# A change to a kernel

A Trainium2 kernel in Tile for eight cores. Each change is traced through the code before it is run; then its result is given, and at the end why.

## The inputs

From the reference program:

~~~python
kernel_name = 'mk_conv_attn_hybrid_d2_conv_nchw128_cc7736'
~~~

The reference program's inputs, by name, type and shape, before any split over the cores:

~~~text
x: bfloat16 [32, 128, 32, 32]
L0_conv_weight: bfloat16 [128, 128, 3, 3]
L0_conv_bias: bfloat16 [128]
L1_attn_ln_weight: bfloat16 [128]
L1_attn_ln_bias: bfloat16 [128]
L1_ffn_router_w: bfloat16 [128, 8]
L1_ffn_router_b: bfloat16 [8]
L1_ffn_expert_w: bfloat16 [8, 128, 128]
L1_ffn_expert_b: bfloat16 [8, 128]
~~~

## The kernel

This version passes the check below.

~~~python
import math
from contextlib import nullcontext
from concourse import bass, mybir
from concourse.libnrt import CoreAddress, get_dma_mask_from_physical
from concourse.masks import make_identity
from concourse.replica_groups import logical_to_physical_core_id
ACTF = mybir.ActivationFunctionType
ALU = mybir.AluOpType
AX = mybir.AxisListType
F32 = mybir.dt.float32
BF16 = mybir.dt.bfloat16
LN2 = math.log(2.0)
PSB = {"S": 2, "pa": 2, "c": 1, "m": 1}
def input_shard_spec():
    return {"x": (("core_a", "core_b", "hbm"), None, None, None)}
def kernel(tc, ins, outs):
    nc = tc.nc
    PE, ACT, DVE, POOL, SP = nc.tensor, nc.scalar, nc.vector, nc.gpsimd, nc.sync
    NI = 4
    out = outs[0]
    out_v = out[:, :, :, :].rearrange("(r i) c h w -> i c r (h w)", i=NI)
    def bc(ap, shape):
        return ap.broadcast_to(shape)
    with (
        tc.sbuf_pool(name="const", bufs=1) as cp,
        tc.sbuf_pool(name="big", bufs=2) as bp,
        tc.sbuf_pool(name="mid", bufs=2) as mp,
        tc.sbuf_pool(name="small", bufs=3) as sp,
        tc.tile_pool(name="dram", bufs=4, space=bass.MemoryType.DRAM) as dp,
        tc.psum_pool(name="ps", bufs=1) as pp,
    ):
        ACT.preload_act_table_set("natural_log_exp_and_others")
        xr = cp.tile([128, NI, 1024], BF16, name="xr")
        def load_x(i):
            SP.dma_start(out=xr[:, i, :], in_=ins["x"][i].rearrange("c h w -> c (h w)"))
        load_x(0)
        wf = cp.tile([128, 128, 9], BF16, name="wf")
        ACT.dma_start(out=wf[:], in_=ins["L0_conv_weight"][:, :, :, :].rearrange("f c i j -> f c (i j)"))
        ident = cp.tile([128, 128], BF16, name="ident")
        make_identity(nc, ident[:])
        grp = cp.tile([128, 128], F32, name="grp")
        POOL.memset(grp[:], 0.25)
        g3 = grp[:].rearrange("p (a b) -> p a b", b=4)
        POOL.affine_select(out=g3, in_=g3, compare_op=ALU.is_ge, fill=0.0, base=0, pattern=[[-4, 32], [0, 4]], channel_multiplier=1)
        POOL.affine_select(out=g3, in_=g3, compare_op=ALU.is_ge, fill=0.0, base=3, pattern=[[4, 32], [0, 4]], channel_multiplier=-1)
        cbias = {}
        for v in (1e-5, 18 * LN2, 1e-6):
            t = cp.tile([128, 1], F32, name="c%d" % len(cbias))
            POOL.memset(t[:], float(v))
            cbias[v] = t
        xps = []
        for k in range(2):
            t = cp.tile([128, 3, 34, 32], BF16, name="xp%d" % k)
            DVE.memset(t[:, :, 0, :], 0.0)
            DVE.memset(t[:, :, 33, :], 0.0)
            DVE.memset(t[:, 0, :, 0:1], 0.0)
            DVE.memset(t[:, 2, :, 31:32], 0.0)
            xps.append(t)
        rows = {}
        for nm, key, n in (("cb", "L0_conv_bias", 128), ("lw", "L1_attn_ln_weight", 128), ("lb", "L1_attn_ln_bias", 128), ("rb", "L1_ffn_router_b", 8)):
            t = cp.tile([128, n], BF16, name=nm)
            ACT.dma_start(out=t[:], in_=ins[key][:].unsqueeze(0).broadcast_to([128, n]))
            rows[nm] = t
        for i in range(1, NI):
            load_x(i)
        we = cp.tile([128, 8, 128], BF16, name="we")
        ACT.dma_start(out=we[:], in_=ins["L1_ffn_expert_w"][:, :, :].rearrange("e d c -> d e c"))
        rw = cp.tile([128, 8], BF16, name="rw")
        ACT.dma_start(out=rw[:], in_=ins["L1_ffn_router_w"][:, :])
        evs = []
        for k in range(2):
            t = cp.tile([128, 7, 1024], BF16, name="ev%d" % k)
            (DVE if k else POOL).memset(t[:], 0.0)
            evs.append(t)
        gcount = [0]
        st = [dict(parts=[]) for _ in range(NI)]
        def group_norm(imgs):
            n = len(imgs)
            gs = sp.tile([128, n, 2, 6], F32, name="gs%d" % n, bufs=1)
            mv = sp.tile([128, n, 2], F32, name="mv%d" % n, bufs=1)
            for k, i in enumerate(imgs):
                for h in range(2):
                    DVE.bn_stats(out=gs[:, k, h, :], in_=xr[:, i, 512 * h : 512 * h + 512])
                DVE.bn_aggr(out=mv[:, k, :], in_=gs[:, k].rearrange("p a b -> p (a b)"))
            sq = sp.tile([128, n], F32, name="sq%d" % n, bufs=1)
            DVE.tensor_tensor(out=sq[:], in0=mv[:, :, 0], in1=mv[:, :, 0], op=ALU.mult)
            DVE.tensor_tensor(out=mv[:, :, 1], in0=mv[:, :, 1], in1=sq[:], op=ALU.add)
            pg = pp.tile([128, n, 2], F32, name="pg", tag="m", bufs=1)
            PE.matmul(pg[:].rearrange("p a b -> p (a b)"), grp[:], mv[:].rearrange("p a b -> p (a b)"))
            gm = sp.tile([128, n, 2], F32, name="gm%d" % n, bufs=1)
            DVE.tensor_copy(out=gm[:], in_=pg[:])
            gv = sp.tile([128, n], F32, name="gv%d" % n, bufs=1)
            DVE.tensor_tensor(out=gv[:], in0=gm[:, :, 0], in1=gm[:, :, 0], op=ALU.mult)
            DVE.tensor_tensor(out=gv[:], in0=gm[:, :, 1], in1=gv[:], op=ALU.subtract)
            gl = sp.tile([128, n], F32, name="gl%d" % n, bufs=1)
            ACT.activation(gl[:], gv[:], ACTF.Ln, bias=cbias[1e-5][:])
            gr = sp.tile([128, n], F32, name="gr%d" % n, bufs=1)
            ACT.activation(gr[:], gl[:], ACTF.Exp, scale=-0.5)
            gb = sp.tile([128, n], F32, name="gb%d" % n, bufs=1)
            DVE.scalar_tensor_tensor(out=gb[:], in0=gm[:, :, 0], scalar=-1.0, in1=gr[:], op0=ALU.mult, op1=ALU.mult)
            for k, i in enumerate(imgs):
                st[i].update(gsc=gr[:, k : k + 1], gbi=gb[:, k : k + 1])
        def ln_stats(src, n, pre):
            bs = sp.tile([128, n, 6], F32, name=pre + "bs")
            mv = sp.tile([128, n, 2], F32, name=pre + "mv")
            for b in range(n):
                DVE.bn_stats(out=bs[:, b, :], in_=src[:, b, :])
                DVE.bn_aggr(out=mv[:, b, :], in_=bs[:, b, :])
            return mv
        def rstd_of(mv, n, eps, pre):
            lv = sp.tile([128, n], F32, name=pre + "lv")
            ACT.activation(lv[:], mv[:, :, 1], ACTF.Ln, bias=cbias[eps][:])
            r = sp.tile([128, n], F32, name=pre + "r")
            ACT.activation(r[:], lv[:], ACTF.Exp, scale=-0.5)
            return r
        def a_conv(i, tag):
            d = st[i]
            xp = xps[i % 2]
            x3 = xr[:, i, :].rearrange("p (h w) -> p h w", w=32)
            for eng, j, o0, i0, n in ((DVE, 1, 0, 0, 32), (POOL, 0, 1, 0, 31), (DVE, 2, 0, 1, 31)):
                last = eng.tensor_scalar(out=xp[:, j, 1:33, o0 : o0 + n], in0=x3[:, :, i0 : i0 + n], scalar1=d["gsc"], scalar2=d["gbi"], op0=ALU.mult, op1=ALU.add)
            t = mp.tile([128, 8, 128], F32, name="t", bufs=3)
            bs = sp.tile([128, 8, 6], F32, name="abs")
            mv = sp.tile([128, 8, 2], F32, name="amv")
            for h in range(2):
                pc = pp.tile([128, 4, 128], F32, name="pc", tag=tag, bufs=PSB[tag])
                for k in range(4):
                    b = 4 * h + k
                    PE.matmul(pc[:, k, :], xr[:, i, 128 * b : 128 * b + 128], ident[:], start=True, stop=False)
                    for tap in (1, 4, 7, 2, 5, 8, 0, 3, 6):
                        ti, tj = divmod(tap, 3)
                        PE.matmul(pc[:, k, :], xp[:, tj, 4 * b + ti : 4 * b + ti + 4, :].rearrange("p a b -> p (a b)"), wt[:, tap, :], start=False, stop=(tap == 6))
                DVE.tensor_tensor(out=t[:, 4 * h : 4 * h + 4, :], in0=pc[:], in1=bc(rows["cb"][:].unsqueeze(1), [128, 4, 128]), op=ALU.add)
                for b in range(4 * h, 4 * h + 4):
                    DVE.bn_stats(out=bs[:, b, :], in_=t[:, b, :])
                    DVE.bn_aggr(out=mv[:, b, :], in_=bs[:, b, :])
            d.update(t=t, mv=mv)
            return last
        def a_chain(i):
            d = st[i]
            t, mv = d["t"], d["mv"]
            lv = sp.tile([128, 2, 8], F32, name="alv")
            DVE.tensor_scalar(out=lv[:, 0, :], in0=mv[:, :, 1], scalar1=1e-5, scalar2=None, op0=ALU.add)
            DVE.scalar_tensor_tensor(out=lv[:, 1, :], in0=lv[:, 0, :], scalar=1e-24 / 128, in1=mv[:, :, 1], op0=ALU.mult, op1=ALU.max)
            lq = sp.tile([128, 2, 8], F32, name="alq")
            ACT.activation(lq[:], lv[:], ACTF.Ln, scale=2.0**36)
            rs = sp.tile([128, 2, 8], F32, name="ars")
            ACT.activation(rs[:], lq[:], ACTF.Exp, scale=-0.5, bias=cbias[18 * LN2][:])
            rstd, xs = rs[:, 0, :], rs[:, 1, :]
            nmu = sp.tile([128, 8], F32, name="nmu")
            DVE.tensor_scalar(out=nmu[:], in0=mv[:, :, 0], scalar1=-1.0, scalar2=None, op0=ALU.mult)
            xb = sp.tile([128, 8], F32, name="xb")
            DVE.tensor_tensor(out=xb[:], in0=nmu[:], in1=xs, op=ALU.mult)
            xn = mp.tile([128, 8, 128], BF16, name="xn", bufs=1)
            z = mp.tile([128, 8, 128], BF16, name="z")
            zab = mp.tile([128, 8, 2, 128], BF16, name="zab")
            for b in range(5, 8):
                ACT.activation(xn[:, b, :], t[:, b, :], ACTF.Identity, scale=xs[:, b : b + 1], bias=xb[:, b : b + 1])
            for b in range(5):
                DVE.tensor_scalar(out=xn[:, b, :], in0=t[:, b, :], scalar1=mv[:, b, 0:1], scalar2=xs[:, b : b + 1], op0=ALU.subtract, op1=ALU.mult)
            pt = pp.tile([128, 8, 128], BF16, name="pt", tag="S", bufs=2)
            for b in range(8):
                PE.transpose(pt[:, b, :], xn[:, b, :], ident[:])
            xnT = mp.tile([128, 1024], BF16, name="xnT")
            ACT.copy(xnT[:], pt[:].rearrange("p a b -> p (a b)"))
            nM = sp.tile([128, 8], F32, name="nM")
            DVE.tensor_tensor(out=nM[:], in0=xs, in1=xs, op=ALU.mult)
            DVE.scalar_tensor_tensor(out=nM[:], in0=nM[:], scalar=-2.0, in1=mv[:, :, 1], op0=ALU.mult, op1=ALU.mult)
            eM = sp.tile([128, 2, 8], F32, name="eM")
            ACT.activation(eM[:, 0, :], nM[:], ACTF.Exp, scale=-1.0)
            ACT.activation(eM[:, 1, :], nM[:], ACTF.Exp, scale=1.0)
            rA = sp.tile([128, 8], F32, name="rA")
            DVE.tensor_tensor(out=rA[:], in0=rstd, in1=eM[:, 0, :], op=ALU.mult)
            for b in range(8):
                POOL.tensor_scalar(out=z[:, b, :], in0=t[:, b, :], scalar1=nmu[:, b : b + 1], scalar2=rstd[:, b : b + 1], op0=ALU.add, op1=ALU.mult)
            for b in range(8):
                POOL.tensor_scalar(out=zab[:, b, 0, :], in0=t[:, b, :], scalar1=nmu[:, b : b + 1], scalar2=rA[:, b : b + 1], op0=ALU.add, op1=ALU.mult)
            POOL.tensor_tensor(out=t[:], in0=t[:], in1=bc(rows["lb"][:].unsqueeze(1), [128, 8, 128]), op=ALU.add)
            d.update(xnT=xnT, nM=nM, eM=eM, z=z, zab=zab, tb=t)
        def stage_b(i):
            d = st[i]
            E = bp.tile([128, 8, 1024], BF16, name="E")
            rsum = sp.tile([128, 8], F32, name="rsum")
            ri = sp.tile([128, 8], F32, name="ri")
            xnT = d["xnT"]
            for m in range(8):
                ps = pp.tile([128, 1024], F32, name="ps", tag="S", bufs=2)
                for h in range(2):
                    PE.matmul(ps[:, 512 * h : 512 * h + 512], xnT[:, 128 * m : 128 * m + 128], xnT[:, 512 * h : 512 * h + 512])
                ACT.activation(E[:, m, :], ps[:], ACTF.Exp, scale=2.0 / 128, bias=d["nM"][:, m : m + 1], accum_out=rsum[:, m : m + 1])
                if m % 2 == 1:
                    DVE.reciprocal(out=ri[:, m - 1 : m + 1], in_=rsum[:, m - 1 : m + 1])
                    for b in (m - 1, m):
                        DVE.tensor_scalar(out=d["zab"][:, b, 1, :], in0=d["z"][:, b, :], scalar1=ri[:, b : b + 1], scalar2=-0.1, op0=ALU.mult, op1=ALU.mult)
            sA = sp.tile([128, 8], F32, name="sA")
            DVE.scalar_tensor_tensor(out=sA[:], in0=ri[:], scalar=-0.1, in1=d["eM"][:, 1, :], op0=ALU.mult, op1=ALU.mult)
            d.update(E=E, sA=sA)
        def c_av(i, b0, n):
            d = st[i]
            E, z, zab, sA = d["E"], d["z"], d["zab"], d["sA"]
            u = mp.tile([128, n, 128], F32, name="u%d" % n, tag="u", bufs=1)
            y = mp.tile([128, n, 128], F32, name="y%d" % n, tag="y", bufs=2)
            bs = sp.tile([128, n, 6], F32, name="cbs%d" % n)
            mv = sp.tile([128, n, 2], F32, name="cmv%d" % n)
            for p in range(n // 2):
                pa = pp.tile([128, 2, 2, 128], F32, name="pa", tag="pa", bufs=2)
                for k in range(2):
                    q = 2 * p + k
                    nb = b0 + q
                    for m in range(8):
                        PE.matmul(pa[:, k].rearrange("p a b -> p (a b)"), E[:, m, 128 * nb : 128 * nb + 128], zab[:, m].rearrange("p a b -> p (a b)"), start=(m == 0), stop=False)
                    PE.matmul(pa[:, k, 1, :], ident[:], z[:, nb, :], start=False, stop=True)
                    ACT.activation(u[:, q, :], pa[:, k, 0, :], ACTF.Copy, scale=sA[:, nb : nb + 1])
                yl = DVE.tensor_tensor(out=y[:, 2 * p : 2 * p + 2, :], in0=pa[:, :, 1, :], in1=u[:, 2 * p : 2 * p + 2, :], op=ALU.add)
                for q in (2 * p, 2 * p + 1):
                    DVE.bn_stats(out=bs[:, q, :], in_=y[:, q, :])
                    DVE.bn_aggr(out=mv[:, q, :], in_=bs[:, q, :])
            d["parts"].append(dict(b0=b0, n=n, y=y, mv=mv))
            return yl
        def c_chain(i, part, dma=True):
            d = st[i]
            pd = d["parts"][part]
            b0, n, y, mv = pd["b0"], pd["n"], pd["y"], pd["mv"]
            r2 = rstd_of(mv, n, 1e-6, "c%d" % n)
            nb2 = sp.tile([128, n], F32, name="nb2%d" % n)
            DVE.scalar_tensor_tensor(out=nb2[:], in0=mv[:, :, 0], scalar=-1.0, in1=r2[:], op0=ALU.mult, op1=ALU.mult)
            o = mp.tile([128, n, 128], BF16, name="o%d" % n, tag="o", bufs=2)
            t2b = mp.tile([128, n, 128], BF16, name="t2b%d" % n, tag="t2b", bufs=1)
            bs = sp.tile([128, n, 6], F32, name="ebs%d" % n)
            mv3 = sp.tile([128, n, 2], F32, name="emv%d" % n)
            w = min(n, 4)
            for h in range(n // w):
                sl = slice(w * h, w * h + w)
                for b in range(w * h, w * h + w):
                    ACT.activation(o[:, b, :], y[:, b, :], ACTF.Identity, scale=r2[:, b : b + 1], bias=nb2[:, b : b + 1])
                DVE.tensor_tensor(out=o[:, sl, :], in0=o[:, sl, :], in1=bc(rows["lw"][:].unsqueeze(1), [128, w, 128]), op=ALU.mult)
                DVE.tensor_tensor(out=t2b[:, sl, :], in0=o[:, sl, :], in1=d["tb"][:, b0 + w * h : b0 + w * h + w, :], op=ALU.add)
                for b in range(w * h, w * h + w):
                    DVE.bn_stats(out=bs[:, b, :], in_=t2b[:, b, :])
                    DVE.bn_aggr(out=mv3[:, b, :], in_=bs[:, b, :])
            r3 = rstd_of(mv3, n, 1e-5, "e%d" % n)
            pt = pp.tile([128, n, 128], BF16, name="pt2", tag="m", bufs=1)
            for b in range(n):
                PE.transpose(pt[:, b, :], t2b[:, b, :], ident[:])
            t2T = mp.tile([128, n, 128], BF16, name="t2T%d" % n, tag="t2T")
            ACT.copy(t2T[:], pt[:])
            pl = pp.tile([128, n, 8], F32, name="pl", tag="m", bufs=1)
            for b in range(n):
                PE.matmul(pl[:, b, :], t2T[:, b, :], rwh[:], start=True, stop=False)
                PE.matmul(pl[:, b, :], t2T[:, b, :], rwl[:], start=False, stop=True)
            S8 = [128, n, 8]
            r3b = bc(r3[:].unsqueeze(2), S8)
            l = sp.tile(S8, F32, name="l%d" % n)
            for b in range(n):
                DVE.scalar_tensor_tensor(out=l[:, b, :], in0=pl[:, b, :], scalar=r3[:, b : b + 1], in1=rbt[:], op0=ALU.mult, op1=ALU.add)
            mx = sp.tile(S8, F32, name="mx%d" % n)
            for b in range(n):
                DVE.max(out=mx[:, b, :], in_=l[:, b, :])
            dl = sp.tile([128, n, 9], F32, name="dl%d" % n)
            DVE.tensor_tensor(out=dl[:, :, 0:8], in0=l[:], in1=bc(mx[:, :, 0:1], S8), op=ALU.subtract)
            DVE.tensor_tensor(out=dl[:, :, 8:9], in0=mx[:, :, 1:2], in1=mx[:, :, 0:1], op=ALU.subtract)
            el = sp.tile([128, n, 9], F32, name="el%d" % n)
            ACT.activation(el[:], dl[:], ACTF.Exp)
            k1 = sp.tile(S8, F32, name="k1%d" % n)
            DVE.tensor_tensor(out=k1[:], in0=l[:], in1=bc(mx[:, :, 1:2], S8), op=ALU.is_ge)
            den = sp.tile([128, n, 1], F32, name="den%d" % n)
            DVE.tensor_scalar(out=den[:], in0=el[:, :, 8:9], scalar1=1.0, scalar2=None, op0=ALU.add)
            DVE.reciprocal(out=den[:], in_=den[:])
            DVE.tensor_tensor(out=k1[:], in0=k1[:], in1=el[:, :, 0:8], op=ALU.mult)
            g = sp.tile([128, 2, 8, 8], BF16, name="g%d" % n, bufs=2)
            if n < 8:
                POOL.memset(g[:], 0.0)
            DVE.tensor_tensor(out=k1[:], in0=k1[:], in1=bc(den[:], S8), op=ALU.mult)
            DVE.tensor_tensor(out=g[:, 0, :n, :], in0=k1[:], in1=r3b, op=ALU.mult)
            DVE.tensor_copy(out=g[:, 1, :n, :], in_=k1[:])
            pgt = pp.tile([128, 128], BF16, name="pgt", tag="m", bufs=1)
            PE.transpose(pgt[:], g[:].rearrange("p a b e -> p (a b e)"), ident[:])
            gT = sp.tile([128, 128], BF16, name="gT")
            gl = DVE.tensor_copy(out=gT[:], in_=pgt[:])
            gbc = bp.tile([128, 8, n, 128], BF16, name="gbc%d" % n, tag="gbc")
            if dma:
                gd = dp.tile([8, n, 128], BF16, name="gd%d" % n)
                SP.dma_start(out=gd[:, :, :].rearrange("e b t -> b e t"), in_=gT[0 : 8 * n, :])
                for h in range(2):
                    gl = SP.dma_start(out=gbc[:, 4 * h : 4 * h + 4].rearrange("p a b t -> p (a b t)"), in_=gd[4 * h : 4 * h + 4, :, :].rearrange("e b t -> (e b t)").unsqueeze(0).broadcast_to([128, 4 * n * 128]))
            pd.update(g=g, gT=gT, gbc=gbc, t2T=t2T, dma=dma)
            return gl
        def gather(ev, ob, N):
            with tc.collective(replica_groups=[list(range(8))], shared_outs=[ev[:]], sems=1, alternate_barrier_sems=True) as cc:
                for arm in tc.SwitchCoreId([mybir.EngineType.Pool], n=256):
                    r = arm.logical % 8
                    base = arm.logical - r
                    phys = [logical_to_physical_core_id(base + k, arm.node_id_4) for k in range(8)]
                    masks = [get_dma_mask_from_physical(phys[k], phys[0]) for k in range(8)]
                    if r == 0:
                        cc.wait_entry_barrier(synchronizes=[ev[:]])
                        cc.wait_inc(cc.sems[0], sum(bin(m).count("1") for m in masks[1:]), acquire=[ev[:]], expected_ns=4000)
                    else:
                        dst = CoreAddress.from_physical(phys[0])
                        cc.remote_dma(ev[:, r - 1, :N], ob[:], remote_sem=cc.sems[0], pid=dst.pnc, routing_id=dst.rid, dma_engine_mask=masks[r])
        def stage_d(i, part, ptag="c", zg_after=None, out_after=None):
            pd = st[i]["parts"][part]
            b0, n, gbc, gT, g = pd["b0"], pd["n"], pd["gbc"], pd["gT"], pd["g"]
            t2T = pd["t2T"][:].rearrange("p a b -> p (a b)")
            N = 128 * n
            gb = gbc[:].rearrange("p e b t -> p e (b t)")
            w = min(N, 512)
            with tc.issue_after(zg_after.ins) if zg_after is not None else nullcontext():
                for e in range(0, 8, 2):
                    if not pd["dma"]:
                        pb = pp.tile([128, 2, N], F32, name="pb", tag="S", bufs=2)
                        for k in range(2):
                            for b in range(n):
                                PE.matmul(pb[:, k, 128 * b : 128 * b + 128], bc(g[:, 0, b, e + k : e + k + 1], [128, 128]), ident[:])
                        DVE.tensor_tensor(out=gb[:, e, :], in0=pb[:, 0, :], in1=t2T, op=ALU.mult)
                        ACT.copy(gb[:, e + 1, :], pb[:, 1, :])
                        DVE.tensor_tensor(out=gb[:, e + 1, :], in0=t2T, in1=gb[:, e + 1, :], op=ALU.mult)
                    elif e == 6:
                        for k in range(2):
                            POOL.tensor_tensor(out=gb[:, e + k, :], in0=t2T, in1=gb[:, e + k, :], op=ALU.mult)
                    else:
                        DVE.tensor_tensor(out=gb[:, e : e + 2, :], in0=bc(t2T.unsqueeze(1), [128, 2, N]), in1=gb[:, e : e + 2, :], op=ALU.mult)
            ob = mp.tile([128, N], BF16, name="ob%d" % n, tag="ob")
            for h in range(N // w):
                pf = pp.tile([128, w], F32, name="pf%d" % w, tag=ptag, bufs=PSB[ptag])
                hs = slice(w * h, w * h + w)
                PE.matmul(pf[:], ident[:], t2T[:, hs], start=True, stop=False, skip_group_check=True)
                for k in range(w // 128):
                    PE.matmul(pf[:, 128 * k : 128 * k + 128], bsel[:, 4 * h + k, :], gT[:], start=False, stop=False, skip_group_check=True)
                for e in range(8):
                    PE.matmul(pf[:], wec[:, e, :], gb[:, e, hs], start=False, stop=(e == 7), skip_group_check=True)
                ACT.copy(ob[:, hs], pf[:])
            cols = slice(128 * b0, 128 * b0 + N)
            ev = evs[gcount[0] % len(evs)]
            gcount[0] += 1
            gather(ev, ob, N)
            with tc.issue_after(out_after.ins) if out_after is not None else nullcontext():
                SP.dma_start(out=out_v[i][:, 0, cols], in_=ob[:])
                SP.dma_start(out=out_v[i][:, 1:8, cols], in_=ev[:, :, :N])
        group_norm([0])
        wt = cp.tile([128, 9, 128], BF16, name="wt")
        for t0 in range(0, 9, 8):
            n = min(8, 9 - t0)
            pw = pp.tile([128, 8, 128], BF16, name="pw", tag="S", bufs=2)
            for k in range(n):
                PE.transpose(pw[:, k, :], wf[:, :, t0 + k], ident[:])
            ACT.copy(wt[:, t0 : t0 + n, :], pw[:, :n, :])
        last = a_conv(0, "pa")
        a_chain(0)
        with tc.issue_after(last.ins):
            group_norm([1, 2, 3])
        stage_b(0)
        a_conv(1, "pa")
        a_chain(1)
        with tc.issue_after(last.ins):
            o128 = cp.tile([128, 128], BF16, name="o128")
            POOL.memset(o128[:], 1.0 / 128)
            wec = cp.tile([128, 8, 128], BF16, name="wec")
            for h in range(2):
                pm = pp.tile([128, 4, 128], F32, name="pm", tag="m", bufs=1)
                PE.matmul(pm[:].rearrange("p a b -> p (a b)"), o128[:], we[:, 4 * h : 4 * h + 4, :].rearrange("p a b -> p (a b)"))
                DVE.tensor_tensor(out=wec[:, 4 * h : 4 * h + 4, :], in0=we[:, 4 * h : 4 * h + 4, :], in1=pm[:], op=ALU.subtract)
            pm = pp.tile([128, 8], F32, name="pm", tag="m", bufs=1)
            PE.matmul(pm[:], o128[:], rw[:])
            rwc = cp.tile([128, 8], F32, name="rwc")
            rwh = cp.tile([128, 8], BF16, name="rwh")
            rwl = cp.tile([128, 8], BF16, name="rwl")
            DVE.tensor_tensor(out=rwc[:], in0=rw[:], in1=pm[:], op=ALU.subtract)
            DVE.tensor_copy(out=rwh[:], in_=rwc[:])
            DVE.tensor_tensor(out=rwl[:], in0=rwc[:], in1=rwh[:], op=ALU.subtract)
            tie = cp.tile([128, 8], F32, name="tie")
            POOL.iota(tie[:], [[1, 8]], base=0, channel_multiplier=0, allow_small_or_imprecise_dtypes=True)
            rbt = cp.tile([128, 8], F32, name="rbt")
            DVE.scalar_tensor_tensor(out=rbt[:], in0=tie[:], scalar=-1e-7, in1=rows["rb"][:], op0=ALU.mult, op1=ALU.add)
            bsel = cp.tile([128, 8, 128], BF16, name="bsel")
            POOL.memset(bsel[:], 0.0)
            for b in range(8):
                SP.dma_start(out=bsel[64 + 8 * b : 72 + 8 * b, b, :], in_=ins["L1_ffn_expert_b"][:, :])
        stage_b(1)
        c_av(0, 0, 8)
        c_chain(0, 0)
        a_conv(2, "c")
        a_chain(2)
        stage_b(2)
        y1 = c_av(1, 0, 8)
        q1 = c_chain(1, 0)
        a_conv(3, "c")
        a_chain(3)
        stage_d(0, 0, zg_after=y1, out_after=q1)
        stage_b(3)
        c_av(2, 0, 8)
        q2 = c_chain(2, 0)
        c_av(3, 0, 4)
        y3 = c_av(3, 4, 4)
        stage_d(1, 0, zg_after=y3, out_after=q2)
        q3 = c_chain(3, 0)
        g3 = c_chain(3, 1, dma=False)
        stage_d(2, 0, zg_after=y3, out_after=q3)
        stage_d(3, 0, "pa", zg_after=g3)
        stage_d(3, 1, "pa")
~~~

## The check

Each version is built for the chip and then run in the instruction-level simulator with its race detector on. The run must end, and the outputs must be finite and agree with the reference within bounds. A version can fail by a data race, a semaphore race, a deadlock, NaN or inf, wrong values, a read of memory that it has not written, or a refusal by the build. The simulator fills memory that was never written with NaN and refuses most reads of bytes that still belong to an earlier tile. Tile gives a tile its slot at its first write; tiles of one tag take their slots in the order in which the code first writes them, while other ready work may be reordered; a deadlock over slots is found when the kernel is built.

## Change 1, to the kernel above

~~~diff
--- before.py
+++ after.py
@@ -10,7 +10,7 @@
 F32 = mybir.dt.float32
 BF16 = mybir.dt.bfloat16
 LN2 = math.log(2.0)
-PSB = {"S": 2, "pa": 2, "c": 1, "m": 1}
+PSB = {"S": 2, "pa": 3, "m": 1}
 def input_shard_spec():
     return {"x": (("core_a", "core_b", "hbm"), None, None, None)}
 def kernel(tc, ins, outs):
@@ -74,29 +74,33 @@
             evs.append(t)
         gcount = [0]
         st = [dict(parts=[]) for _ in range(NI)]
-        def group_norm(imgs):
-            n = len(imgs)
-            gs = sp.tile([128, n, 2, 6], F32, name="gs%d" % n, bufs=1)
-            mv = sp.tile([128, n, 2], F32, name="mv%d" % n, bufs=1)
+        def group_norm(imgs, on_act):
+            n, nm = len(imgs), imgs[0]
+            mv = sp.tile([128, n, 2], F32, name="mv%d" % nm, bufs=1)
             for k, i in enumerate(imgs):
-                for h in range(2):
-                    DVE.bn_stats(out=gs[:, k, h, :], in_=xr[:, i, 512 * h : 512 * h + 512])
-                DVE.bn_aggr(out=mv[:, k, :], in_=gs[:, k].rearrange("p a b -> p (a b)"))
-            sq = sp.tile([128, n], F32, name="sq%d" % n, bufs=1)
-            DVE.tensor_tensor(out=sq[:], in0=mv[:, :, 0], in1=mv[:, :, 0], op=ALU.mult)
-            DVE.tensor_tensor(out=mv[:, :, 1], in0=mv[:, :, 1], in1=sq[:], op=ALU.add)
+                if on_act:
+                    junk = mp.tile([128, 1024], BF16, name="junk", tag="xn", bufs=1)
+                    ACT.activation(junk[:], xr[:, i, :], ACTF.Identity, scale=1.0 / 1024, accum_out=mv[:, k, 0:1])
+                    ACT.activation(junk[:], xr[:, i, :], ACTF.Square, scale=1.0 / 32, accum_out=mv[:, k, 1:2])
+                else:
+                    gs = sp.tile([128, 2, 6], F32, name="gs%d" % nm, bufs=1)
+                    for h in range(2):
+                        DVE.bn_stats(out=gs[:, h, :], in_=xr[:, i, 512 * h : 512 * h + 512])
+                    DVE.bn_aggr(out=mv[:, k, :], in_=gs[:].rearrange("p a b -> p (a b)"))
+                    DVE.scalar_tensor_tensor(out=mv[:, k, 1:2], in0=mv[:, k, 0:1], scalar=mv[:, k, 0:1], in1=mv[:, k, 1:2], op0=ALU.mult, op1=ALU.add)
+            yield
             pg = pp.tile([128, n, 2], F32, name="pg", tag="m", bufs=1)
             PE.matmul(pg[:].rearrange("p a b -> p (a b)"), grp[:], mv[:].rearrange("p a b -> p (a b)"))
-            gm = sp.tile([128, n, 2], F32, name="gm%d" % n, bufs=1)
+            gm = sp.tile([128, n, 2], F32, name="gm%d" % nm, bufs=1)
             DVE.tensor_copy(out=gm[:], in_=pg[:])
-            gv = sp.tile([128, n], F32, name="gv%d" % n, bufs=1)
+            gv = sp.tile([128, n], F32, name="gv%d" % nm, bufs=1)
             DVE.tensor_tensor(out=gv[:], in0=gm[:, :, 0], in1=gm[:, :, 0], op=ALU.mult)
             DVE.tensor_tensor(out=gv[:], in0=gm[:, :, 1], in1=gv[:], op=ALU.subtract)
-            gl = sp.tile([128, n], F32, name="gl%d" % n, bufs=1)
+            gl = sp.tile([128, n], F32, name="gl%d" % nm, bufs=1)
             ACT.activation(gl[:], gv[:], ACTF.Ln, bias=cbias[1e-5][:])
-            gr = sp.tile([128, n], F32, name="gr%d" % n, bufs=1)
+            gr = sp.tile([128, n], F32, name="gr%d" % nm, bufs=1)
             ACT.activation(gr[:], gl[:], ACTF.Exp, scale=-0.5)
-            gb = sp.tile([128, n], F32, name="gb%d" % n, bufs=1)
+            gb = sp.tile([128, n], F32, name="gb%d" % nm, bufs=1)
             DVE.scalar_tensor_tensor(out=gb[:], in0=gm[:, :, 0], scalar=-1.0, in1=gr[:], op0=ALU.mult, op1=ALU.mult)
             for k, i in enumerate(imgs):
                 st[i].update(gsc=gr[:, k : k + 1], gbi=gb[:, k : k + 1])
@@ -113,29 +117,31 @@
             r = sp.tile([128, n], F32, name=pre + "r")
             ACT.activation(r[:], lv[:], ACTF.Exp, scale=-0.5)
             return r
-        def a_conv(i, tag):
+        def a_conv(i):
             d = st[i]
             xp = xps[i % 2]
             x3 = xr[:, i, :].rearrange("p (h w) -> p h w", w=32)
             for eng, j, o0, i0, n in ((DVE, 1, 0, 0, 32), (POOL, 0, 1, 0, 31), (DVE, 2, 0, 1, 31)):
-                last = eng.tensor_scalar(out=xp[:, j, 1:33, o0 : o0 + n], in0=x3[:, :, i0 : i0 + n], scalar1=d["gsc"], scalar2=d["gbi"], op0=ALU.mult, op1=ALU.add)
+                eng.tensor_scalar(out=xp[:, j, 1:33, o0 : o0 + n], in0=x3[:, :, i0 : i0 + n], scalar1=d["gsc"], scalar2=d["gbi"], op0=ALU.mult, op1=ALU.add)
             t = mp.tile([128, 8, 128], F32, name="t", bufs=3)
             bs = sp.tile([128, 8, 6], F32, name="abs")
             mv = sp.tile([128, 8, 2], F32, name="amv")
+            d.update(t=t, mv=mv)
             for h in range(2):
-                pc = pp.tile([128, 4, 128], F32, name="pc", tag=tag, bufs=PSB[tag])
+                pc = pp.tile([128, 4, 128], F32, name="pc", tag="pa", bufs=3)
                 for k in range(4):
                     b = 4 * h + k
                     PE.matmul(pc[:, k, :], xr[:, i, 128 * b : 128 * b + 128], ident[:], start=True, stop=False)
                     for tap in (1, 4, 7, 2, 5, 8, 0, 3, 6):
                         ti, tj = divmod(tap, 3)
-                        PE.matmul(pc[:, k, :], xp[:, tj, 4 * b + ti : 4 * b + ti + 4, :].rearrange("p a b -> p (a b)"), wt[:, tap, :], start=False, stop=(tap == 6))
+                        PE.matmul(pc[:, k, :], xp[:, tj, 4 * b + ti : 4 * b + ti + 4, :].rearrange("p a b -> p (a b)"), w["wt"][:, tap, :], start=False, stop=(tap == 6))
+                    if k < 3:
+                        yield
                 DVE.tensor_tensor(out=t[:, 4 * h : 4 * h + 4, :], in0=pc[:], in1=bc(rows["cb"][:].unsqueeze(1), [128, 4, 128]), op=ALU.add)
                 for b in range(4 * h, 4 * h + 4):
                     DVE.bn_stats(out=bs[:, b, :], in_=t[:, b, :])
                     DVE.bn_aggr(out=mv[:, b, :], in_=bs[:, b, :])
-            d.update(t=t, mv=mv)
-            return last
+                yield
         def a_chain(i):
             d = st[i]
             t, mv = d["t"], d["mv"]
@@ -158,11 +164,6 @@
                 ACT.activation(xn[:, b, :], t[:, b, :], ACTF.Identity, scale=xs[:, b : b + 1], bias=xb[:, b : b + 1])
             for b in range(5):
                 DVE.tensor_scalar(out=xn[:, b, :], in0=t[:, b, :], scalar1=mv[:, b, 0:1], scalar2=xs[:, b : b + 1], op0=ALU.subtract, op1=ALU.mult)
-            pt = pp.tile([128, 8, 128], BF16, name="pt", tag="S", bufs=2)
-            for b in range(8):
-                PE.transpose(pt[:, b, :], xn[:, b, :], ident[:])
-            xnT = mp.tile([128, 1024], BF16, name="xnT")
-            ACT.copy(xnT[:], pt[:].rearrange("p a b -> p (a b)"))
             nM = sp.tile([128, 8], F32, name="nM")
             DVE.tensor_tensor(out=nM[:], in0=xs, in1=xs, op=ALU.mult)
             DVE.scalar_tensor_tensor(out=nM[:], in0=nM[:], scalar=-2.0, in1=mv[:, :, 1], op0=ALU.mult, op1=ALU.mult)
@@ -176,6 +177,12 @@
             for b in range(8):
                 POOL.tensor_scalar(out=zab[:, b, 0, :], in0=t[:, b, :], scalar1=nmu[:, b : b + 1], scalar2=rA[:, b : b + 1], op0=ALU.add, op1=ALU.mult)
             POOL.tensor_tensor(out=t[:], in0=t[:], in1=bc(rows["lb"][:].unsqueeze(1), [128, 8, 128]), op=ALU.add)
+            yield
+            pt = pp.tile([128, 8, 128], BF16, name="pt", tag="S", bufs=2)
+            for b in range(8):
+                PE.transpose(pt[:, b, :], xn[:, b, :], ident[:])
+            xnT = mp.tile([128, 1024], BF16, name="xnT")
+            ACT.copy(xnT[:], pt[:].rearrange("p a b -> p (a b)"))
             d.update(xnT=xnT, nM=nM, eM=eM, z=z, zab=zab, tb=t)
         def stage_b(i):
             d = st[i]
@@ -192,6 +199,8 @@
                     DVE.reciprocal(out=ri[:, m - 1 : m + 1], in_=rsum[:, m - 1 : m + 1])
                     for b in (m - 1, m):
                         DVE.tensor_scalar(out=d["zab"][:, b, 1, :], in0=d["z"][:, b, :], scalar1=ri[:, b : b + 1], scalar2=-0.1, op0=ALU.mult, op1=ALU.mult)
+                if m < 7:
+                    yield
             sA = sp.tile([128, 8], F32, name="sA")
             DVE.scalar_tensor_tensor(out=sA[:], in0=ri[:], scalar=-0.1, in1=d["eM"][:, 1, :], op0=ALU.mult, op1=ALU.mult)
             d.update(E=E, sA=sA)
@@ -203,7 +212,7 @@
             bs = sp.tile([128, n, 6], F32, name="cbs%d" % n)
             mv = sp.tile([128, n, 2], F32, name="cmv%d" % n)
             for p in range(n // 2):
-                pa = pp.tile([128, 2, 2, 128], F32, name="pa", tag="pa", bufs=2)
+                pa = pp.tile([128, 2, 2, 128], F32, name="pa", tag="pa", bufs=3)
                 for k in range(2):
                     q = 2 * p + k
                     nb = b0 + q
@@ -211,12 +220,16 @@
                         PE.matmul(pa[:, k].rearrange("p a b -> p (a b)"), E[:, m, 128 * nb : 128 * nb + 128], zab[:, m].rearrange("p a b -> p (a b)"), start=(m == 0), stop=False)
                     PE.matmul(pa[:, k, 1, :], ident[:], z[:, nb, :], start=False, stop=True)
                     ACT.activation(u[:, q, :], pa[:, k, 0, :], ACTF.Copy, scale=sA[:, nb : nb + 1])
+                    if k == 0:
+                        yield
                 yl = DVE.tensor_tensor(out=y[:, 2 * p : 2 * p + 2, :], in0=pa[:, :, 1, :], in1=u[:, 2 * p : 2 * p + 2, :], op=ALU.add)
                 for q in (2 * p, 2 * p + 1):
                     DVE.bn_stats(out=bs[:, q, :], in_=y[:, q, :])
                     DVE.bn_aggr(out=mv[:, q, :], in_=bs[:, q, :])
+                if p < n // 2 - 1:
+                    yield
             d["parts"].append(dict(b0=b0, n=n, y=y, mv=mv))
-            return yl
+            d["yl"] = yl
         def c_chain(i, part, dma=True):
             d = st[i]
             pd = d["parts"][part]
@@ -228,31 +241,33 @@
             t2b = mp.tile([128, n, 128], BF16, name="t2b%d" % n, tag="t2b", bufs=1)
             bs = sp.tile([128, n, 6], F32, name="ebs%d" % n)
             mv3 = sp.tile([128, n, 2], F32, name="emv%d" % n)
-            w = min(n, 4)
-            for h in range(n // w):
-                sl = slice(w * h, w * h + w)
-                for b in range(w * h, w * h + w):
+            nw = min(n, 4)
+            for h in range(n // nw):
+                sl = slice(nw * h, nw * h + nw)
+                for b in range(nw * h, nw * h + nw):
                     ACT.activation(o[:, b, :], y[:, b, :], ACTF.Identity, scale=r2[:, b : b + 1], bias=nb2[:, b : b + 1])
-                DVE.tensor_tensor(out=o[:, sl, :], in0=o[:, sl, :], in1=bc(rows["lw"][:].unsqueeze(1), [128, w, 128]), op=ALU.mult)
-                DVE.tensor_tensor(out=t2b[:, sl, :], in0=o[:, sl, :], in1=d["tb"][:, b0 + w * h : b0 + w * h + w, :], op=ALU.add)
-                for b in range(w * h, w * h + w):
+                DVE.tensor_tensor(out=o[:, sl, :], in0=o[:, sl, :], in1=bc(rows["lw"][:].unsqueeze(1), [128, nw, 128]), op=ALU.mult)
+                DVE.tensor_tensor(out=t2b[:, sl, :], in0=o[:, sl, :], in1=d["tb"][:, b0 + nw * h : b0 + nw * h + nw, :], op=ALU.add)
+                for b in range(nw * h, nw * h + nw):
                     DVE.bn_stats(out=bs[:, b, :], in_=t2b[:, b, :])
                     DVE.bn_aggr(out=mv3[:, b, :], in_=bs[:, b, :])
             r3 = rstd_of(mv3, n, 1e-5, "e%d" % n)
+            yield
             pt = pp.tile([128, n, 128], BF16, name="pt2", tag="m", bufs=1)
             for b in range(n):
                 PE.transpose(pt[:, b, :], t2b[:, b, :], ident[:])
             t2T = mp.tile([128, n, 128], BF16, name="t2T%d" % n, tag="t2T")
             ACT.copy(t2T[:], pt[:])
+            yield
             pl = pp.tile([128, n, 8], F32, name="pl", tag="m", bufs=1)
             for b in range(n):
-                PE.matmul(pl[:, b, :], t2T[:, b, :], rwh[:], start=True, stop=False)
-                PE.matmul(pl[:, b, :], t2T[:, b, :], rwl[:], start=False, stop=True)
+                PE.matmul(pl[:, b, :], t2T[:, b, :], w["rwh"][:], start=True, stop=False)
+                PE.matmul(pl[:, b, :], t2T[:, b, :], w["rwl"][:], start=False, stop=True)
             S8 = [128, n, 8]
             r3b = bc(r3[:].unsqueeze(2), S8)
             l = sp.tile(S8, F32, name="l%d" % n)
             for b in range(n):
-                DVE.scalar_tensor_tensor(out=l[:, b, :], in0=pl[:, b, :], scalar=r3[:, b : b + 1], in1=rbt[:], op0=ALU.mult, op1=ALU.add)
+                DVE.scalar_tensor_tensor(out=l[:, b, :], in0=pl[:, b, :], scalar=r3[:, b : b + 1], in1=w["rbt"][:], op0=ALU.mult, op1=ALU.add)
             mx = sp.tile(S8, F32, name="mx%d" % n)
             for b in range(n):
                 DVE.max(out=mx[:, b, :], in_=l[:, b, :])
@@ -273,6 +288,8 @@
             DVE.tensor_tensor(out=k1[:], in0=k1[:], in1=bc(den[:], S8), op=ALU.mult)
             DVE.tensor_tensor(out=g[:, 0, :n, :], in0=k1[:], in1=r3b, op=ALU.mult)
             DVE.tensor_copy(out=g[:, 1, :n, :], in_=k1[:])
+            pd.update(g=g, t2T=t2T, dma=dma)
+            yield
             pgt = pp.tile([128, 128], BF16, name="pgt", tag="m", bufs=1)
             PE.transpose(pgt[:], g[:].rearrange("p a b e -> p (a b e)"), ident[:])
             gT = sp.tile([128, 128], BF16, name="gT")
@@ -283,8 +300,7 @@
                 SP.dma_start(out=gd[:, :, :].rearrange("e b t -> b e t"), in_=gT[0 : 8 * n, :])
                 for h in range(2):
                     gl = SP.dma_start(out=gbc[:, 4 * h : 4 * h + 4].rearrange("p a b t -> p (a b t)"), in_=gd[4 * h : 4 * h + 4, :, :].rearrange("e b t -> (e b t)").unsqueeze(0).broadcast_to([128, 4 * n * 128]))
-            pd.update(g=g, gT=gT, gbc=gbc, t2T=t2T, dma=dma)
-            return gl
+            pd.update(gT=gT, gbc=gbc, gl=gl)
         def gather(ev, ob, N):
             with tc.collective(replica_groups=[list(range(8))], shared_outs=[ev[:]], sems=1, alternate_barrier_sems=True) as cc:
                 for arm in tc.SwitchCoreId([mybir.EngineType.Pool], n=256):
@@ -298,13 +314,13 @@
                     else:
                         dst = CoreAddress.from_physical(phys[0])
                         cc.remote_dma(ev[:, r - 1, :N], ob[:], remote_sem=cc.sems[0], pid=dst.pnc, routing_id=dst.rid, dma_engine_mask=masks[r])
-        def stage_d(i, part, ptag="c", zg_after=None, out_after=None):
+        def stage_d(i, part, zg_after=None, out_after=None, pool=True):
             pd = st[i]["parts"][part]
             b0, n, gbc, gT, g = pd["b0"], pd["n"], pd["gbc"], pd["gT"], pd["g"]
             t2T = pd["t2T"][:].rearrange("p a b -> p (a b)")
             N = 128 * n
             gb = gbc[:].rearrange("p e b t -> p e (b t)")
-            w = min(N, 512)
+            W = min(N, 512)
             with tc.issue_after(zg_after.ins) if zg_after is not None else nullcontext():
                 for e in range(0, 8, 2):
                     if not pd["dma"]:
@@ -315,21 +331,27 @@
                         DVE.tensor_tensor(out=gb[:, e, :], in0=pb[:, 0, :], in1=t2T, op=ALU.mult)
                         ACT.copy(gb[:, e + 1, :], pb[:, 1, :])
                         DVE.tensor_tensor(out=gb[:, e + 1, :], in0=t2T, in1=gb[:, e + 1, :], op=ALU.mult)
-                    elif e == 6:
+                    elif e == 6 and pool:
                         for k in range(2):
                             POOL.tensor_tensor(out=gb[:, e + k, :], in0=t2T, in1=gb[:, e + k, :], op=ALU.mult)
                     else:
                         DVE.tensor_tensor(out=gb[:, e : e + 2, :], in0=bc(t2T.unsqueeze(1), [128, 2, N]), in1=gb[:, e : e + 2, :], op=ALU.mult)
+                    if not pd["dma"] and e < 6:
+                        yield
             ob = mp.tile([128, N], BF16, name="ob%d" % n, tag="ob")
-            for h in range(N // w):
-                pf = pp.tile([128, w], F32, name="pf%d" % w, tag=ptag, bufs=PSB[ptag])
-                hs = slice(w * h, w * h + w)
+            if pd["dma"]:
+                yield
+            for h in range(N // W):
+                pf = pp.tile([128, W], F32, name="pf%d" % W, tag="pa", bufs=3)
+                hs = slice(W * h, W * h + W)
                 PE.matmul(pf[:], ident[:], t2T[:, hs], start=True, stop=False, skip_group_check=True)
-                for k in range(w // 128):
-                    PE.matmul(pf[:, 128 * k : 128 * k + 128], bsel[:, 4 * h + k, :], gT[:], start=False, stop=False, skip_group_check=True)
+                for k in range(W // 128):
+                    PE.matmul(pf[:, 128 * k : 128 * k + 128], w["bsel"][:, 4 * h + k, :], gT[:], start=False, stop=False, skip_group_check=True)
                 for e in range(8):
-                    PE.matmul(pf[:], wec[:, e, :], gb[:, e, hs], start=False, stop=(e == 7), skip_group_check=True)
+                    PE.matmul(pf[:], w["wec"][:, e, :], gb[:, e, hs], start=False, stop=(e == 7), skip_group_check=True)
                 ACT.copy(ob[:, hs], pf[:])
+                if h < N // W - 1:
+                    yield
             cols = slice(128 * b0, 128 * b0 + N)
             ev = evs[gcount[0] % len(evs)]
             gcount[0] += 1
@@ -337,22 +359,16 @@
             with tc.issue_after(out_after.ins) if out_after is not None else nullcontext():
                 SP.dma_start(out=out_v[i][:, 0, cols], in_=ob[:])
                 SP.dma_start(out=out_v[i][:, 1:8, cols], in_=ev[:, :, :N])
-        group_norm([0])
-        wt = cp.tile([128, 9, 128], BF16, name="wt")
-        for t0 in range(0, 9, 8):
-            n = min(8, 9 - t0)
-            pw = pp.tile([128, 8, 128], BF16, name="pw", tag="S", bufs=2)
-            for k in range(n):
-                PE.transpose(pw[:, k, :], wf[:, :, t0 + k], ident[:])
-            ACT.copy(wt[:, t0 : t0 + n, :], pw[:, :n, :])
-        last = a_conv(0, "pa")
-        a_chain(0)
-        with tc.issue_after(last.ins):
-            group_norm([1, 2, 3])
-        stage_b(0)
-        a_conv(1, "pa")
-        a_chain(1)
-        with tc.issue_after(last.ins):
+        def conv_weights():
+            wt = cp.tile([128, 9, 128], BF16, name="wt")
+            for t0 in range(0, 9, 8):
+                n = min(8, 9 - t0)
+                pw = pp.tile([128, 8, 128], BF16, name="pw", tag="S", bufs=2)
+                for k in range(n):
+                    PE.transpose(pw[:, k, :], wf[:, :, t0 + k], ident[:])
+                ACT.copy(wt[:, t0 : t0 + n, :], pw[:, :n, :])
+            w["wt"] = wt
+        def other_weights():
             o128 = cp.tile([128, 128], BF16, name="o128")
             POOL.memset(o128[:], 1.0 / 128)
             wec = cp.tile([128, 8, 128], BF16, name="wec")
@@ -376,25 +392,109 @@
             POOL.memset(bsel[:], 0.0)
             for b in range(8):
                 SP.dma_start(out=bsel[64 + 8 * b : 72 + 8 * b, b, :], in_=ins["L1_ffn_expert_b"][:, :])
-        stage_b(1)
-        c_av(0, 0, 8)
-        c_chain(0, 0)
-        a_conv(2, "c")
-        a_chain(2)
-        stage_b(2)
-        y1 = c_av(1, 0, 8)
-        q1 = c_chain(1, 0)
-        a_conv(3, "c")
-        a_chain(3)
-        stage_d(0, 0, zg_after=y1, out_after=q1)
-        stage_b(3)
-        c_av(2, 0, 8)
-        q2 = c_chain(2, 0)
-        c_av(3, 0, 4)
-        y3 = c_av(3, 4, 4)
-        stage_d(1, 0, zg_after=y3, out_after=q2)
-        q3 = c_chain(3, 0)
-        g3 = c_chain(3, 1, dma=False)
-        stage_d(2, 0, zg_after=y3, out_after=q3)
-        stage_d(3, 0, "pa", zg_after=g3)
-        stage_d(3, 1, "pa")
+            w.update(rwh=rwh, rwl=rwl, rbt=rbt, wec=wec, bsel=bsel)
+        def steps(gen, n=100):
+            for _ in range(n):
+                try:
+                    next(gen)
+                except StopIteration:
+                    return
+        def mix(*gens):
+            gens = list(gens)
+            while gens:
+                for g in list(gens):
+                    try:
+                        next(g)
+                    except StopIteration:
+                        gens.remove(g)
+        w = {}
+        with tc.manual_schedule(engines={mybir.EngineType.PE}):
+            gn0, gn1, gn2 = group_norm([0], False), group_norm([1], True), group_norm([2, 3], True)
+            steps(gn0)
+            conv_weights()
+            cv = [a_conv(i) for i in range(NI)]
+            ac = [a_chain(i) for i in range(NI)]
+            sb = [stage_b(i) for i in range(NI)]
+            av = [c_av(i, 0, 8) for i in range(3)] + [c_av(3, 0, 4), c_av(3, 4, 4)]
+            cc_ = [c_chain(i, 0) for i in range(3)] + [c_chain(3, 0, dma=False), c_chain(3, 1, dma=False)]
+            steps(cv[0], 6)
+            steps(gn1, 1)
+            steps(cv[0])
+            steps(gn1)
+            steps(ac[0], 1)
+            steps(gn2, 1)
+            steps(ac[0])
+            steps(sb[0], 2)
+            steps(cv[1], 1)
+            mix(sb[0], cv[1])
+            steps(cv[1])
+            steps(ac[1], 1)
+            steps(gn2)
+            other_weights()
+            steps(av[0], 2)
+            steps(ac[1])
+            mix(sb[1], av[0])
+            steps(av[0])
+            steps(cc_[0], 1)
+            steps(cv[2])
+            steps(ac[2], 1)
+            steps(cc_[0], 1)
+            steps(av[1], 1)
+            steps(cc_[0], 1)
+            steps(av[1], 1)
+            steps(ac[2])
+            for k in range(3):
+                steps(sb[2], 1)
+                steps(av[1], 1)
+            steps(cc_[0])
+            for k in range(3):
+                steps(sb[2], 1)
+                steps(av[1], 1)
+            steps(av[1])
+            steps(cc_[1], 1)
+            steps(sb[2], 1)
+            steps(cv[3], 2)
+            steps(sb[2])
+            steps(cv[3])
+            steps(ac[3], 1)
+            steps(cc_[1], 1)
+            d0 = stage_d(0, 0, zg_after=st[1]["yl"], out_after=None)
+            steps(d0, 2)
+            steps(cc_[1], 1)
+            steps(d0)
+            steps(av[2], 2)
+            steps(ac[3])
+            for k in range(3):
+                steps(sb[3], 1)
+                steps(av[2], 1)
+            steps(cc_[1])
+            for k in range(3):
+                steps(sb[3], 1)
+                steps(av[2], 1)
+            steps(av[2])
+            steps(cc_[2], 1)
+            steps(sb[3])
+            steps(av[3])
+            steps(cc_[2], 1)
+            steps(cc_[3], 1)
+            steps(av[4], 2)
+            steps(cc_[2], 1)
+            steps(av[4])
+            steps(cc_[4], 1)
+            d1 = stage_d(1, 0, zg_after=st[3]["yl"])
+            steps(cc_[3], 1)
+            steps(d1, 1)
+            steps(cc_[2])
+            steps(d1, 1)
+            steps(cc_[3], 1)
+            steps(cc_[4], 1)
+            steps(d1)
+            steps(cc_[4], 1)
+            steps(cc_[3])
+            d3a = stage_d(3, 0)
+            steps(d3a)
+            steps(cc_[4])
+            d2 = stage_d(2, 0, zg_after=st[3]["parts"][1]["gl"], pool=False)
+            steps(d2)
+            d3b = stage_d(3, 1)
+            steps(d3b)
~~~

### Trace

1. Hunks in order.
 - `PSB`: tag "pa" gets 3 bufs and "c" goes.
 - `group_norm`: becomes a generator with an ACT path. `junk` shares tag "xn" (bufs=1), and sums go to `mv` through `accum_out`.
 - `a_conv`: a generator; `pc` moves to tag "pa".
 - `a_chain`: yields before `pt`.
 - `stage_b` and `c_av`: yields added; `d["yl"]` replaces the return.
 - `c_chain`: three yields; `w` becomes `nw`, and weights come from dict `w`.
 - `stage_d`: a generator; `pf` on "pa", new `pool` flag, `W`.
 - Weights: moved into two functions.
 - Tail: a hand-written order under `tc.manual_schedule(engines={PE})`. Part (3,0) is now `dma=False`, and `out_after` is no longer used.

2. PSUM space. "S" is 2 × 4 KiB (`ps` [128,1024] F32), which is 4 banks. "pa" is 3 × 2 KiB, or 3 banks. "m" is 1 bank. The total is 8 banks, which is all there are, so it fits.

3. ACT statistics. `ACTF.Identity, scale=1.0 / 1024, accum_out=mv[:, k, 0:1]` sums to the mean over 1024 elements. `ACTF.Square, scale=1.0 / 32` sums x²/1024, giving E[x²]. The DVE path forms mean·mean + var with `scalar_tensor_tensor`, the same quantity. `rsum` already uses `accum_out` into an F32 column with a BF16 main output. The values agree.

4. Does `junk` on tag "xn" with one slot block? First-write order is junk(1), xn0, junk(2), junk(3), xn1. junk(2) needs xn0's transposes, which `steps(ac[0])` emits right after `steps(gn2, 1)`. That step of gn2 has no PE work before its yield, so the transposes are not held up.

5. Names and dictionary reads. `w["wt"]` is set by `conv_weights()` before `steps(cv[0], 6)`. `rwh`, `rwl`, `rbt`, `wec` and `bsel` are set by `other_weights()` before any `cc_` generator starts. `st[1]["yl"]` exists after `steps(av[1])`. `st[3]["parts"][1]["gl"]` exists after the last `steps(cc_[4])`. Each `stage_d` first runs after its chain's fourth step, so `gT` and `gbc` are present.

6. SBUF slots through the first three images.
 - "y" (2): y2 needs y0, freed by step 1 of `cc_[0]`; y3a needs y1, freed by step 1 of `cc_[1]`; y3b needs y2, freed by step 1 of `cc_[2]`. All are emitted earlier.
 - "t" (3): t3 needs t0, whose last reader is step 1 of `cc_[0]`, also earlier.
 - E, z and zab (2 each): image 2 needs av[0] finished and image 3 needs av[1] finished. Both hold.
 - "g4" has two bufs for two tiles.

7. Tag "t2T": `mp.tile(..., tag="t2T")` gives no bufs, so it has the pool's 2 slots. A t2T lives from step 2 of its chain until its `stage_d` has done the products and the `pf` matmuls. t2T(0) is written in `cc_[0]` step 2 and t2T(1) in `cc_[1]` step 2. t2T(2), in `cc_[2]` step 2, takes the slot that `steps(d0)` releases. At the creation of `d1` the slots hold t2T(1) and t2T(2).

8. The tail with those two slots. The emitted sequence is:
 - `steps(cc_[3], 1)`, its step 2: `pt2` in "m", then `ACT.copy(t2T[:], pt[:])` into t2T(3a).
 - `steps(d1, 1)`: products only, as far as the `if pd["dma"]: yield`.
 - `steps(cc_[2])`: `pgt` in "m".
 - `steps(d1, 1)`: the h=0 `pf` matmuls.
 - `steps(cc_[3], 1)`: `pl` in "m".
 - `steps(cc_[4], 1)`, its step 2: `pt2` in "m", copied to t2T(3b).
 - `steps(d1)`: the h=1 `pf` matmuls.
 - `cc_[4]` step 3, `cc_[3]` step 4, d3a, `cc_[4]` step 4, d2, d3b.

9. Can t2T(3a) get a slot? t2T(1) is freed only after d1's two `pf` groups, and t2T(2) only after d2. The copy that empties `pt2` of `cc_[3]` therefore waits for d1's h=1 matmuls. "m" has one slot, so `pgt` of `cc_[2]` waits for that `pt2`. If PE follows emitted order, as `manual_schedule` with PE suggests, `pgt` stands ahead of d1's `pf` matmuls, and the circle closes: `pgt` → `pt2` release → copy → t2T(1) release → d1 matmuls → behind `pgt`.

10. Does this rest wholly on PE being in program order? If PE were free, d1's matmuls need nothing from `pgt` of `cc_[2]`, and this circle would open. The next one must then be tested.

11. t2T(3b) in `cc_[4]` step 2 needs t2T(2) or t2T(3a) freed.
 - t2T(2) is freed by d2, whose DVE products sit under `tc.issue_after` on `st[3]["parts"][1]["gl"]`. That is the `gT` copy of `cc_[4]`, which depends on its `pl` matmuls reading t2T(3b). This is a circle.
 - t2T(3a) is freed by d3a, whose `pf` group reads `gT` from `pgt` of `cc_[3]`. That `pgt` is first written in "m" after `pt2` of `cc_[4]`, which leaves "m" only through the copy into t2T(3b). This is also a circle.

 Both ways out are blocked by one-tag write order, a data dependence and the `issue_after` edge, without any assumption about PE order. The earlier version had `zg_after=y3` on d2 and finished part 0's chain before part 1's, so neither circle existed there.

12. Remaining places. "gbc" (2): (3,0) needs d1 and (3,1) needs d3a or d2, and both come before d3b. "ev" buffers are used as 0,1,0,1,0, each tracked by `shared_outs`. `stage_d` yields inside the `with` only for `dma=False`, where it is `nullcontext`. These add no fault.

13. Forecast: the certain fault is the slot cycle over "t2T" (2 slots) and "m" (1 slot) in the last chains. It stands on every order of the other engines and is met when the kernel is built, before any value is computed. A deadlock is expected.

Verdict before the run: it deadlocks (chance of passing: 4 in 100).

### Result

The version deadlocked.

~~~text
concourse.bass_interp.DeadlockException: Deadlock detected!
Tile t2T4_2270 (needed by I-2271, InstTensorCopy from kernel.py::260) is waiting for a slot of tag 't2T' of pool 'mid' (bufs=2); all of that tag's slots are held by t2T8_1434, t2T8_2101.
Tile pgt_2278 (needed by I-2279, InstMatmult from kernel.py::294) is waiting for a slot of tag 'm' of pool 'ps' (bufs=1); all of that tag's slots are held by pt2_2265.
If the tiles on a line above must be live at the same time, raise bufs= for their tag or give some of them another tag.
Core 0, ins I-2281, InstTensorCopy from kernel.py::296 deadlocked waiting for instruction I-2279, InstMatmult from kernel.py::294 to complete in instruction I-2281
Core 0, ins I-2284, InstDMACopy from kernel.py::300 deadlocked waiting for instruction I-2281, InstTensorCopy from kernel.py::296 to complete in instruction I-2284
Core 0, ins I-2285, InstDMACopy from kernel.py::302 deadlocked waiting for instruction I-2284, InstDMACopy from kernel.py::300 to complete in instruction I-2285
Core 0, ins I-2286, InstDMACopy from kernel.py::302 deadlocked waiting for instruction I-2284, InstDMACopy from kernel.py::300 to complete in instruction I-2286
Core 0, ins I-2288, InstMatmult from kernel.py::347 deadlocked waiting for instruction I-2279, InstMatmult from kernel.py::294 to start in instruction I-2288
Core 0, ins I-2289, InstMatmult from kernel.py::349 deadlocked waiting for instruction I-2288, InstMatmult from kernel.py::347 to start in instruction I-2289
Core 0, ins I-2290, InstMatmult from kernel.py::349 deadlocked waiting for instruction I-2288, InstMatmult from kernel.py::347 to start in instruction I-2290
Core 0, ins I-2290, InstMatmult from kernel.py::349 deadlocked waiting for instruction I-2289, InstMatmult from kernel.py::349 to start in instruction I-2290
Core 0, ins I-2291, InstMatmult from kernel.py::349 deadlocked waiting for instruction I-2290, InstMatmult from kernel.py::349 to start in instruction I-2291
[cut]
~~~

## Trying a fix

Step 9 found it: t2T4_2270 is image 3's first part, the holders t2T8_1434 and t2T8_2101 are images 1 and 2, and pt2_2265 bars pgt_2278. A third "t2T" slot, image 0's after d0, admits t2T4_2270 and also breaks step 11's circles.

~~~diff
--- before.py
+++ after.py
@@ -257,5 +257,5 @@
             for b in range(n):
                 PE.transpose(pt[:, b, :], t2b[:, b, :], ident[:])
-            t2T = mp.tile([128, n, 128], BF16, name="t2T%d" % n, tag="t2T")
+            t2T = mp.tile([128, n, 128], BF16, name="t2T%d" % n, tag="t2T", bufs=3)
             ACT.copy(t2T[:], pt[:])
             yield
~~~

With three slots, part (3,0) takes image 0's, and (3,1) takes image 1's after d1's second matmul group, which TensorE reaches before the next "m" write. The extra 2 KiB per partition brings SBUF to about 197 KiB of 208. The later chains keep at most three such tiles live. The remaining risk is a race or wrong value that the deadlock hid in the new order; none is seen. Chance of passing: 86 in 100.

The patched version passed the check.

The pass confirms that a third slot ends the slot deadlock and that no race or wrong value showed; the patched version was not run on a chip. It cures the fault: the emitted order stays, no wait is added, and only 2048 B per partition is given up. Part (3,1) still waits for d1's second matmul group. Step 11's circles were not tested alone. The printed lines show no other place to mend.

## Why change 1 failed

The rule is that, once all slots of its tag are held, a tile gets its slot only when an earlier tile of that tag is released, and that at least one such release must not stand behind an instruction that waits for that slot. It comes from the code: two slots for "t2T", one for "m", and PE held to emitted order by `tc.manual_schedule`.

Before change 1 the same copy also had two slots. There `stage_d(1, 0, ...)` was written before `c_chain(3, 0)`, and PE was not under manual order, so image 1's tile could be released first.

On a chip. The build stops while the instructions are being ordered, so no program exists and nothing reaches a chip.

The trace in hindsight. The forecast was right, with the right cause. Step 9 decided it, on the emitted order listed in step 8. Recounted: 4 + 3 + 1 = 8 PSUM banks; five `t2T` tiles on two slots; the order of `cc_[3]`, d1 and `cc_[2]` as printed. Step 9 leaned on PE keeping emitted order, which the trace marked as a suggestion of `manual_schedule`; the "to start" waits settle it. Step 11's two circles, which need no PE order, are not shown by the message and were not run alone, though the printed code supports them. The patched version opens them as well, since part (3,1) can take image 1's slot.

To carry over. Above all when an engine's order is fixed by hand and generators interleave, list for each pool tag its first writes and releases in emitted order; check, wherever all slots of a tag are held, that at least one holder's release does not stand behind an instruction that waits, directly or through another tag or a dependence, for a slot of that tag.
